# A change to a kernel

A Trainium2 kernel in Tile. Each change is traced through the code before it is run; then its result is given, and at the end why.

## The inputs

The reference program's inputs, by name, type and shape:

~~~text
x: float32 [4, 256, 256]
ctx_1024: float32 [4, 4096, 256]
L0_xattn_Wq1: float32 [256, 512]
L0_xattn_Wk1: float32 [256, 512]
L0_xattn_Wv1: float32 [256, 512]
L0_xattn_Wk2: float32 [256, 512]
L0_xattn_Wv2: float32 [256, 512]
L0_xattn_Wo: float32 [512, 256]
L0_xattn_bo: float32 [256]
L0_attn_ln_w: float32 [256]
L0_attn_ln_b: float32 [256]
L0_attn_r_w1: float32 [256, 128]
L0_attn_r_b1: float32 [128]
L0_attn_r_w2: float32 [128, 1]
L0_attn_r_b2: float32 [1]
L0_attn_Wq: float32 [256, 256]
L0_attn_bq: float32 [256]
L0_attn_Wk: float32 [256, 256]
L0_attn_bk: float32 [256]
L0_attn_Wv: float32 [256, 256]
L0_attn_bv: float32 [256]
L0_attn_Wo: float32 [256, 256]
L0_attn_bo: float32 [256]
L0_attn_in_w: float32 [256, 1024]
L0_attn_conv_w: float32 [512, 4]
L0_attn_conv_b: float32 [512]
L0_attn_xproj_w: float32 [512, 48]
L0_attn_dt_w: float32 [16, 512]
L0_attn_dt_b: float32 [512]
L0_attn_A_log: float32 [512, 16]
L0_attn_Dp: float32 [512]
L0_attn_out_w: float32 [512, 256]
L0_ffn_router_w: float32 [8, 256]
L0_ffn_w_gate: float32 [8, 512, 256]
L0_ffn_w_up: float32 [8, 512, 256]
L0_ffn_w_down: float32 [8, 256, 512]
~~~

## The kernel

This version passes the check below. Parts that the changes do not touch are left out, as marked.

~~~python
from contextlib import ExitStack
import concourse.bass as bass
import concourse.tile as tile
from concourse import mybir
from concourse.masks import make_identity
from concourse._compat import with_exitstack
F32 = mybir.dt.float32
AF = mybir.ActivationFunctionType
ALU = mybir.AluOpType
AX = mybir.AxisListType
PSUM = bass.MemoryType.PSUM
P = 128
B, T, D = 4, 256, 256
S = 4096
NT = B * T // P
KD = D // P
H, HD = 8, 64
INNER = H * HD
NKEY = S + T
NKT = NKEY // P
GK = 1024
NG = (NKEY + GK - 1) // GK
AH, AHD = 16, 16
KTOP = T // 4
NBOT = T - KTOP
DIN, DS, DC, DTR = 512, 16, 4, 16
NDT = DIN // P
NSS = B * NBOT
E, HID = 8, 512
NHC = HID // P
EPS = 1e-5
def bc(ap, axis, n):
    ap = ap.unsqueeze(axis)
    shape = list(ap.shape)
    shape[axis] = n
    return ap.to_broadcast(shape)
@with_exitstack
def perceiver_layer(ctx: ExitStack, tc: tile.TileContext, a: dict, out: bass.AP):
    nc = tc.nc
    const = ctx.enter_context(tc.tile_pool(name="const", bufs=1))
    resid = ctx.enter_context(tc.tile_pool(name="resid", bufs=1))
    small = ctx.enter_context(tc.tile_pool(name="small", bufs=2))
    x_sb = resid.tile([P, NT, D], F32, name="x_sb")
    nc.sync.dma_start(out=x_sb, in_=a["x"].rearrange("b (h p) d -> p (b h) d", p=P))
    ident = const.tile([P, P], F32, name="ident")
    make_identity(nc, ident)
    ones = const.tile([P, P], F32, name="ones")
    nc.gpsimd.memset(ones, 1.0)
    eps_t = const.tile([P, 1], F32, name="eps_t")
    nc.gpsimd.memset(eps_t, EPS)
    def row_bc(name):
        t = const.tile([P, D], F32, name=f"{name}_bc")
        nc.scalar.dma_start(out=t, in_=a[name].partition_broadcast(P))
        return t
    def col(pool, name, n):
        t = pool.tile([P, n], F32, name=f"{name}_col")
        nc.scalar.dma_start(out=t, in_=a[name].rearrange("(c p) -> p c", p=P))
        return t
    def rows(pool, name, n, m, q=None):
        t = pool.tile([P, n, m], F32, name=f"{name}_sb")
        (q or nc.scalar).dma_start(out=t, in_=a[name].rearrange("(c p) m -> p c m", p=P))
        return t
# ... lines 63 to 69 left out
    r_b2 = const.tile([P, 1], F32, name="r_b2_bc")
    nc.scalar.dma_start(out=r_b2, in_=a["r_b2"].partition_broadcast(P))
    def layernorm(dst, src):
        mv = small.tile([P, NT, 2], F32, name="mv")
        for t in range(NT):
            st = small.tile([P, 6], F32, name="st")
            nc.vector.bn_stats(out=st, in_=src[:, t, :])
            nc.vector.bn_aggr(out=mv[:, t, :], in_=st)
        rs = small.tile([P, NT], F32, name="rs")
        nc.scalar.activation(rs, mv[:, :, 1], AF.Sqrt, bias=eps_t)
        nc.vector.reciprocal(rs, rs)
        for t in range(NT):
            nc.vector.tensor_scalar(
                out=dst[:, t, :], in0=src[:, t, :], scalar1=mv[:, t, 0:1],
                scalar2=rs[:, t : t + 1], op0=ALU.subtract, op1=ALU.mult,
            )
    def transpose_tokens(psp, tag, dst, src):
        for c in range(KD):
            for t0 in range(0, NT, 4):
                pt = psp.tile([P, 512], F32, tag=tag, name="ptok")
                for j in range(4):
                    nc.tensor.transpose(
                        pt[:, j * P : (j + 1) * P], src[:, t0 + j, c * P : (c + 1) * P], ident
                    )
                nc.scalar.copy(dst[:, c, t0 * P : (t0 + 4) * P], pt)
    with ExitStack() as s1:
        wp = s1.enter_context(tc.tile_pool(name="xw", bufs=1))
        big = s1.enter_context(tc.tile_pool(name="xbig", bufs=1))
        ktp = s1.enter_context(tc.tile_pool(name="xkt", bufs=2))
        wk = s1.enter_context(tc.tile_pool(name="xwk", bufs=2))
        ps_s = s1.enter_context(tc.tile_pool(name="ps_s", bufs=2, space=PSUM))
        ps_t = s1.enter_context(tc.tile_pool(name="ps_t", bufs=2, space=PSUM))
        ps_o = s1.enter_context(tc.tile_pool(name="ps_o", bufs=1, space=PSUM))
        wq1 = rows(wp, "wq1", KD, INNER)
        wk2 = rows(wp, "wk2", KD, INNER)
        wv2 = rows(wp, "wv2", KD, INNER)
        wk1 = rows(wp, "wk1", KD, INNER)
        wv1 = rows(wp, "wv1", KD, INNER)
        wo = rows(wp, "xwo", NHC, D)
        bo_bc = row_bc("xbo")
        def load_ctx(b):
            t = big.tile([P, KD, S], F32, tag="ctxT", name="ctxT")
            for h in range(2):
                for c in range(KD):
                    cols = slice(h * (S // 2), (h + 1) * (S // 2))
                    nc.sync.dma_start(
                        out=t[:, c, cols], in_=a["ctxT"][b, c * P : (c + 1) * P, cols]
                    )
            return t
        ctxT = load_ctx(0)
        x1T = big.tile([P, KD, NT * P], F32, name="x1T")
        x1 = wk.tile([P, NT, D], F32, tag="oall", name="x1", bufs=1)
        layernorm(x1, x_sb)
        transpose_tokens(ps_t, "pt", x1T, x1)
        nc.gpsimd.tensor_tensor(x_sb, x_sb, bc(bo_bc, 1, NT), ALU.add)
        for b in range(B):
            if b:
                ctxT = load_ctx(b)
            tok = slice(b * T, (b + 1) * T)
            qT = wk.tile([P, H // 2, T], F32, name="qT")
            ps = ps_s.tile([P, GK], F32, tag="s", name="psq")
            for i in range(H // 2):
                for c in range(KD):
                    nc.tensor.matmul(
                        ps[:, i * T : (i + 1) * T], wq1[:, c, i * P : (i + 1) * P],
                        x1T[:, c, tok], start=(c == 0), stop=(c == KD - 1),
                    )
            nc.vector.tensor_scalar_mul(qT.rearrange("p i t -> p (i t)"), ps, HD ** -0.5)
            ao = wk.tile([P, 2, INNER], F32, name="ao")
            for half in range(2):
                hc = slice(half * 256, half * 256 + 256)
                vt = big.tile([P, NKT, 256], F32, tag="vt", name="vt")
                for k0 in range(0, NKT, 4):
                    n = min(4, NKT - k0)
                    ps = ps_s.tile([P, GK], F32, tag="s", name="psv")
                    for k in range(k0, k0 + n):
                        for c in range(KD):
                            if k < S // P:
                                lhsT, rhs = ctxT[:, c, k * P : (k + 1) * P], wv2[:, c, hc]
                            else:
                                t = 2 * b + k - S // P
                                lhsT, rhs = x1T[:, c, t * P : (t + 1) * P], wv1[:, c, hc]
                            nc.tensor.matmul(
                                ps[:, (k - k0) * 256 : (k - k0 + 1) * 256], lhsT, rhs,
                                start=(c == 0), stop=(c == KD - 1),
                            )
                    nc.vector.tensor_copy(
                        vt[:, k0 : k0 + n, :].rearrange("p k d -> p (k d)"), ps[:, : n * 256]
                    )
                nm = wk.tile([P, 2, 4, NG], F32, name="nm")
                ls = wk.tile([P, 2, 4, NG], F32, name="ls")
                oall = wk.tile([P, 2, 4, NG * HD], F32, tag="oall", name="oall", bufs=1)
                def project_keys(hp):
                    kt = ktp.tile([P, NKEY], F32, tag="kt", name="kt")
                    for g in range(NG):
                        w = min(GK, NKEY - g * GK)
                        ps = ps_s.tile([P, GK], F32, tag="s", name="psk")
                        for j in range(0, w, 512):
                            m = min(512, w - j)
                            for c in range(KD):
                                if g * GK < S:
                                    wt, rhs = wk2, ctxT[:, c, g * GK + j : g * GK + j + m]
                                else:
                                    wt, rhs = wk1, x1T[:, c, tok]
                                nc.tensor.matmul(
                                    ps[:, j : j + m], wt[:, c, hp * P : (hp + 1) * P], rhs,
                                    start=(c == 0), stop=(c == KD - 1),
                                )
                        nc.scalar.copy(kt[:, g * GK : g * GK + w], ps[:, :w])
                    return kt
                def scores(hp, qt, g, kt):
                    w = min(GK, NKEY - g * GK)
                    pss = [ps_s.tile([P, GK], F32, tag="s", name=f"pss{j}") for j in range(2)]
                    for c0 in range(0, w, 512):
                        m = min(512, w - c0)
                        for j in range(2):
                            r = slice(j * HD, (j + 1) * HD)
                            nc.tensor.matmul(
                                pss[j][:, c0 : c0 + m], qT[r, hp, qt * P : (qt + 1) * P],
                                kt[r, g * GK + c0 : g * GK + c0 + m], start=True, stop=True,
                            )
                    pr = []
                    for j in range(2):
                        h = (hp % 2) * 2 + j
                        nc.vector.tensor_reduce(
                            out=nm[:, qt, h, g : g + 1], in_=pss[j][:, :w], axis=AX.X,
                            op=ALU.max, negate=True,
                        )
                        p = wk.tile([P, GK], F32, tag=f"p{j}", name=f"p{j}")
                        nc.scalar.activation(
                            p[:, :w], pss[j][:, :w], AF.Exp, bias=nm[:, qt, h, g : g + 1],
                            accum_out=ls[:, qt, h, g : g + 1],
                        )
                        pr.append(p)
                    return pr
                evac = [0]
                def values(hp, qt, g, pr, po):
                    w = min(GK, NKEY - g * GK)
                    blocks = [(j, c0) for j in range(2) for c0 in range(0, w, 512)]
                    def turn(j, c0):
                        n = min(512, w - c0) // P
                        pt = ps_t.tile([P, 512], F32, tag="pt", name="pt")
                        for i in range(n):
                            nc.tensor.transpose(
                                pt[:, i * P : (i + 1) * P],
                                pr[j][:, c0 + i * P : c0 + (i + 1) * P], ident,
                            )
                        st = wk.tile([P, 512], F32, tag="pts", name="pts", bufs=4)
                        evac[0] += 1
                        if evac[0] % 2:
                            nc.vector.tensor_copy(st[:, : n * P], pt[:, : n * P])
                        else:
                            nc.scalar.copy(st[:, : n * P], pt[:, : n * P])
                        return st
                    def multiply(j, c0, st):
                        h = (hp % 2) * 2 + j
                        n = min(512, w - c0) // P
                        for i in range(n):
                            k = (g * GK + c0) // P + i
                            nc.tensor.matmul(
                                po[j][:, g * HD : (g + 1) * HD], st[:, i * P : (i + 1) * P],
                                vt[:, k, h * HD : (h + 1) * HD],
                                start=(c0 == 0 and i == 0), stop=(c0 + (i + 1) * P == w),
                            )
                    held = None
                    for j, c0 in blocks:
                        st = turn(j, c0)
                        if held is not None:
                            multiply(*held)
                        held = (j, c0, st)
                    multiply(*held)
                    if g == NG - 1:
                        for j in range(2):
                            h = (hp % 2) * 2 + j
                            nc.vector.tensor_copy(oall[:, qt, h, :], po[j])
                held = None
                for hp in (2 * half, 2 * half + 1):
                    kt = project_keys(hp)
                    for qt in range(2):
                        po = None
                        for g in range(NG):
                            pr = scores(hp, qt, g, kt)
                            if held is not None:
                                values(*held)
                            if po is None:
                                po = [
                                    ps_o.tile([P, NG * HD], F32, tag=f"o{j}", name=f"po{j}")
                                    for j in range(2)
                                ]
                            held = (hp, qt, g, pr, po)
                values(*held)
                nmf = nm.rearrange("p q h g -> p (q h) g")
                lsf = ls.rearrange("p q h g -> p (q h) g")
                mm = small.tile([P, 8], F32, name="mm")
                nc.vector.tensor_reduce(out=mm, in_=nmf, axis=AX.X, op=ALU.min)
                wg = small.tile([P, 8, NG], F32, name="wg")
                nc.vector.tensor_tensor(wg, bc(mm, 2, NG), nmf, ALU.subtract)
                nc.scalar.activation(wg, wg, AF.Exp)
                lw = small.tile([P, 8, NG], F32, name="lw")
                nc.vector.tensor_tensor(lw, wg, lsf, ALU.mult)
                ll = small.tile([P, 8], F32, name="ll")
                nc.vector.tensor_reduce(out=ll, in_=lw, axis=AX.X, op=ALU.add)
                nc.vector.reciprocal(ll, ll)
                nc.vector.tensor_tensor(wg, wg, bc(ll, 2, NG), ALU.mult)
                of = oall.rearrange("p q h (g d) -> p (q h g) d", g=NG)
                nc.gpsimd.tensor_tensor(
                    of, of, bc(wg.rearrange("p a g -> p (a g)"), 2, HD), ALU.mult
                )
                for qt in range(2):
                    nc.vector.tensor_reduce(
                        out=ao[:, qt, hc].rearrange("p (h d) -> p h d", h=4),
                        in_=oall[:, qt].rearrange("p h (g d) -> p h d g", g=NG),
                        axis=AX.X, op=ALU.add,
                    )
            for qt in range(2):
                pt = ps_t.tile([P, 512], F32, tag="pt", name="pao")
                for i in range(4):
                    nc.tensor.transpose(
                        pt[:, i * P : (i + 1) * P], ao[:, qt, i * P : (i + 1) * P], ident
                    )
                aoT = wk.tile([P, 512], F32, name="aoT")
                nc.scalar.copy(aoT, pt)
                ps = ps_s.tile([P, GK], F32, tag="s", name="psx")
                for i in range(4):
                    nc.tensor.matmul(
                        ps[:, :D], aoT[:, i * P : (i + 1) * P], wo[:, i, :],
                        start=(i == 0), stop=(i == 3),
                    )
                t = 2 * b + qt
                nc.vector.tensor_tensor(x_sb[:, t, :], x_sb[:, t, :], ps[:, :D], ALU.add)
    w2p = ctx.enter_context(tc.tile_pool(name="w2p", bufs=1))
# ... lines 301 to 311 left out
    dt_w = w2p.tile([DTR, DIN], F32, name="dt_w_sb")
# ... lines 313 to 318 left out
    with ExitStack() as s2:
        keep = s2.enter_context(tc.tile_pool(name="keep", bufs=1))
        ps_a = s2.enter_context(tc.tile_pool(name="ps_a", bufs=2, space=PSUM))
        ps_b = s2.enter_context(tc.tile_pool(name="ps_b", bufs=2, space=PSUM))
        ps_y = s2.enter_context(tc.tile_pool(name="ps_y", bufs=2, space=PSUM))
        uT = keep.tile([P, KD, NSS], F32, name="uT")
        aT = keep.tile([P, KD, B * KTOP], F32, name="aT")
        permT = keep.tile([P, NT, T], F32, name="permT")
        dsort = keep.tile([P, NT, D], F32, name="dsort")
        with tc.tile_pool(name="gate", bufs=1) as gp:
            xn = gp.tile([P, NT, D], F32, name="xn")
            layernorm(xn, x_sb)
            nc.gpsimd.tensor_tensor(x_sb, x_sb, xn, ALU.add)
            xn2 = gp.tile([P, NT, D], F32, name="xn2")
# ... lines 333 to 335 left out
            xnT = gp.tile([P, KD, NT * P], F32, name="xnT")
            transpose_tokens(ps_b, "b", xnT, xn2)
            hT = gp.tile([P, NT * P], F32, name="hT")
            ps = ps_a.tile([P, 2, 512], F32, tag="a", name="psh")
# ... lines 340 to 348 left out
            w2b = gp.tile([P, P], F32, name="w2b")
            nc.vector.tensor_copy(w2b, r_w2[:, 0, :].to_broadcast([P, P]))
            srow = gp.tile([P, B, T], F32, name="srow")
            ps = ps_a.tile([P, 2, 512], F32, tag="a", name="pssc")
# ... lines 353 to 359 left out
            diag = gp.tile([P, NT, P], F32, name="diag")
# ... lines 361 to 363 left out
            scol = gp.tile([P, B, 2], F32, name="scol")
# ... lines 365 to 367 left out
            rank = gp.tile([P, B, 2], F32, name="rank")
            for h in range(2):
                lower = gp.tile([P, T], F32, tag="lower", name="lower", bufs=2)
# ... lines 371 to 376 left out
                gt = gp.tile([P, B, T], F32, tag="gt", name="gt", bufs=2)
                eq = gp.tile([P, B, T], F32, tag="eq", name="eq", bufs=2)
# ... lines 379 to 383 left out
            top = gp.tile([P, B, 2], F32, name="top")
# ... lines 385 to 387 left out
            tri = gp.tile([P, P], F32, name="tri")
# ... lines 389 to 392 left out
            ps = ps_b.tile([P, 512], F32, tag="b", name="psn")
# ... lines 394 to 397 left out
            cnt = gp.tile([P, B, 2], F32, name="cnt")
            nc.vector.tensor_copy(cnt.rearrange("p b h -> p (b h)"), ps[:, 0:NT])
            nc.vector.tensor_tensor(cnt[:, :, 1], cnt[:, :, 1], ps[:, NT : NT + B], ALU.add)
            tokid = gp.tile([P, B, 2], F32, name="tokid")
# ... lines 402 to 405 left out
            low = gp.tile([P, B, 2], F32, name="low")
            nc.vector.tensor_tensor(low, tokid, cnt, ALU.subtract)
            pos = gp.tile([P, B, 2], F32, name="pos")
# ... lines 409 to 412 left out
            posid = gp.tile([P, T], F32, name="posid")
# ... lines 414 to 417 left out
            perm = gp.tile([P, NT, T], F32, name="perm")
# ... lines 419 to 421 left out
            for b in range(B):
                ps = ps_b.tile([P, 512], F32, tag="b", name="psg")
# ... lines 424 to 433 left out
                pt = ps_b.tile([P, 512], F32, tag="b", name="pspt")
# ... lines 435 to 443 left out
        with tc.tile_pool(name="att", bufs=1) as ap_, tc.tile_pool(name="att2", bufs=2) as ap2:
            hm1 = ap_.tile([P, 8], F32, name="hm1")
            hmask = ap_.tile([P, 8], F32, name="hmask")
# ... lines 447 to 454 left out
            qa = ap_.tile([P, KD, T], F32, name="qa")
            ka = ap_.tile([P, KD, T], F32, name="ka")
            for dst, wt, bias, s in ((qa, awq, bq, AHD ** -0.5), (ka, awk, bk, 1.0)):
                ps = ps_b.tile([P, 512], F32, tag="b", name="psqk")
# ... lines 459 to 470 left out
            for b in range(B):
                v = ap_.tile([P, AH // 2, 2, AHD], F32, name=f"vbd{b}")
                nc.gpsimd.memset(v, 0.0)
                ps = ps_b.tile([P, 512], F32, tag="b", name="psva")
# ... lines 475 to 490 left out
            for bp in range(B // 2):
                ps = ps_a.tile([P, 2, 512], F32, tag="a", name="psas")
                for j in range(2):
                    b = 2 * bp + j
                    for m in range(KD):
                        kbd = ap2.tile([P, 8, KTOP], F32, tag="kbd", name="kbd")
# ... lines 497 to 506 left out
                mx = ap2.tile([P, AH], F32, name="amx")
                nc.vector.tensor_reduce(out=mx, in_=sv, axis=AX.X, op=ALU.max)
                pa = ap2.tile([P, AH, KTOP], F32, name="pa")
                nc.vector.tensor_tensor(pa, sv, bc(mx, 2, KTOP), ALU.subtract)
                nc.scalar.activation(pa, pa, AF.Exp)
                sm = ap2.tile([P, AH], F32, name="asm")
                nc.vector.tensor_reduce(out=sm, in_=pa, axis=AX.X, op=ALU.add)
                nc.vector.reciprocal(sm, sm)
                pt = ps_a.tile([P, 2, 512], F32, tag="a", name="psat")
# ... lines 516 to 521 left out
                paT = ap2.tile([P, AH // 2, P], F32, name="paT")
# ... lines 523 to 525 left out
                po = ps_b.tile([P, 512], F32, tag="b", name="psao")
# ... lines 527 to 534 left out
                oa = ap2.tile([P, AH, AHD], F32, name="oa")
# ... lines 536 to 539 left out
                pt = ps_b.tile([P, 512], F32, tag="b", name="psoT")
# ... lines 541 to 544 left out
                oaT = ap2.tile([P, KD, P], F32, name="oaT")
                nc.scalar.copy(oaT.rearrange("p c q -> p (c q)"), pt[:, : KD * P])
                for j in range(2):
                    b = 2 * bp + j
                    pd = ps_b.tile([P, 512], F32, tag="b", name="psad")
# ... lines 550 to 558 left out
        with ExitStack() as s3:
            sp = s3.enter_context(tc.tile_pool(name="ssm", bufs=1))
            xc = sp.tile([P, NDT, NSS], F32, name="xc")
            zs = sp.tile([P, NDT, NSS], F32, name="zs")
            delta = sp.tile([P, NDT, NSS], F32, name="delta")
            projT = sp.tile([DTR + 2 * DS, NSS], F32, name="projT")
            sel = sp.tile([DTR + 2 * DS, 2 * DS, P], F32, name="sel")
# ... lines 566 to 570 left out
            HS = NSS // 2
            def halves(t):
                return t.rearrange("p (n m) -> p n m", n=2)
            with tc.tile_pool(name="pre", bufs=2) as pre:
                def in_proj(m):
                    ps = ps_a.tile([P, 2, 512], F32, tag="a", name="psin")
                    for n in range(2):
                        for c in range(KD):
                            nc.tensor.matmul(
                                ps[:, n, :HS], in_w[:, c, m * P : (m + 1) * P],
                                uT[:, c, n * HS : (n + 1) * HS],
                                start=(c == 0), stop=(c == KD - 1),
                            )
                    return ps
                for m in range(NDT):
                    ps = in_proj(m)
                    xi = pre.tile([P, B, DC - 1 + NBOT], F32, name="xi")
# ... lines 588 to 592 left out
                    acc = pre.tile([P, B, NBOT], F32, name="acc")
# ... lines 594 to 608 left out
                ps = ps_a.tile([P, 2, 512], F32, tag="a", name="pspr")
# ... lines 610 to 617 left out
                ev = pre.tile([P, NDT, NSS], F32, name="ev", bufs=1)
                for m in range(NDT):
                    ps = ps_a.tile([P, 2, 512], F32, tag="a", name="psdt")
# ... lines 621 to 635 left out
            bcp = s3.enter_context(tc.tile_pool(name="bcp", bufs=1))
            grp = s3.enter_context(tc.tile_pool(name="grp", bufs=2))
            SG = 4
            for bh in range(2):
                cols = slice(bh * HS, (bh + 1) * HS)
                bcs = []
                for o, name in ((0, "bb"), (DS, "cb")):
                    t = bcp.tile([P, DS, HS], F32, name=name)
                    for s in range(0, DS, 2):
                        ps = ps_a.tile([P, 2, 512], F32, tag="a", name="psbc")
# ... lines 646 to 653 left out
                for m in range(NDT):
                    du = grp.tile([P, HS], F32, name="du")
                    nc.vector.tensor_tensor(du, delta[:, m, cols], xc[:, m, cols], ALU.mult)
                    py = ps_y.tile([P, 512], F32, tag="y", name="py")
                    for s0 in range(0, DS, SG):
                        da = grp.tile([P, SG, HS], F32, name="da")
# ... lines 660 to 667 left out
                        db = grp.tile([P, SG, HS], F32, name="db")
# ... lines 669 to 671 left out
                        hs = grp.tile([P, SG, HS], F32, name="hs")
# ... lines 673 to 684 left out
                    yv = grp.tile([P, HS], F32, name="yv", bufs=1)
# ... lines 686 to 690 left out
                for b in (2 * bh, 2 * bh + 1):
                    for q, n in ((0, P), (1, NBOT - P)):
                        pd = ps_b.tile([P, 512], F32, tag="b", name="pssd")
# ... lines 694 to 700 left out
                    for h in range(2):
                        pd = ps_b.tile([P, 512], F32, tag="b", name="psback")
# ... lines 703 to 710 left out
    with ExitStack() as s4:
        fp = s4.enter_context(tc.tile_pool(name="ffn", bufs=1))
        fw = s4.enter_context(tc.tile_pool(name="ffw", bufs=3))
        fk = s4.enter_context(tc.tile_pool(name="ffk", bufs=3))
        ps_g = s4.enter_context(tc.tile_pool(name="ps_g", bufs=2, space=PSUM))
        ps_u = s4.enter_context(tc.tile_pool(name="ps_u", bufs=2, space=PSUM))
        ps_d = s4.enter_context(tc.tile_pool(name="ps_d", bufs=3, space=PSUM))
        def load_expert(e):
            ts = []
            for name, n, m in (("gateT", KD, HID), ("upT", KD, HID), ("downT", NHC, D)):
                t = fw.tile([P, n, m], F32, tag=name, name=name)
                nc.sync.dma_start(out=t, in_=a[name][e].rearrange("(c p) m -> p c m", p=P))
                ts.append(t)
            return ts
        experts = [load_expert(0)]
        routerT = rows(fp, "routerT", KD, E, nc.sync)
        x4T = fp.tile([P, KD, NT * P], F32, name="x4T")
        x4 = fp.tile([P, NT, D], F32, name="x4")
        layernorm(x4, x_sb)
        transpose_tokens(ps_d, "d", x4T, x4)
        lg = fp.tile([P, NT, E], F32, name="lg")
        ps = ps_d.tile([P, 512], F32, tag="d", name="pslg")
# ... lines 733 to 739 left out
        before = fp.tile([P, E, E], F32, name="before")
# ... lines 741 to 745 left out
        comb = fp.tile([P, NT, E], F32, name="comb")
        rk = fp.tile([P, NT, E], F32, name="rk")
        for t in range(NT):
            gt = fk.tile([P, E, E], F32, name="gt8")
            eq = fk.tile([P, E, E], F32, name="eq8")
# ... lines 751 to 757 left out
        mx = fp.tile([P, NT], F32, name="fmx")
# ... lines 759 to 762 left out
        sm = fp.tile([P, NT], F32, name="fsm")
# ... lines 764 to 767 left out
        for e in range(E):
# ... lines 769 to 771 left out
            hT = fp.tile([P, NHC, NT * P], F32, tag="hT", name="hTe", bufs=2)
            for n in range(2):
                nn = slice(n * 512, (n + 1) * 512)
                for m in range(NHC):
                    pg = ps_g.tile([P, 512], F32, tag="g", name="pg")
                    pu = ps_u.tile([P, 512], F32, tag="u", name="pu")
# ... lines 778 to 783 left out
                    sg = fk.tile([P, 512], F32, name="sg")
                    nc.scalar.activation(sg, pg, AF.Silu)
                    nc.vector.tensor_tensor(hT[:, m, nn], sg, pu, ALU.mult)
            for t in range(NT):
                pd = ps_d.tile([P, 512], F32, tag="d", name="pde")
# ... lines 789 to 818 left out
def kernel(**inputs):
# ... lines 820 to 824 left out
    for name, v in _layout({k: np.asarray(v) for k, v in inputs.items()}).items():
        v = np.ascontiguousarray(v)
        arrays[f"in_{name}"] = v
        args[name] = nc.dram_tensor(
            f"in_{name}", v.shape, mybir.dt.from_np(v.dtype), kind="ExternalInput"
        ).ap()
    out = nc.dram_tensor("out", (B, T, D), F32, kind="ExternalOutput").ap()
# ... lines 832 to 835 left out
~~~

## The check

Each version is built for the chip and then run in the instruction-level simulator with its race detector on. The run must end, and the outputs must be finite and agree with the reference within bounds. A version can fail by a data race, a semaphore race, a deadlock, NaN or inf, wrong values, a read of memory that it has not written, or a refusal by the build. The simulator fills memory that was never written with NaN and refuses most reads of bytes that still belong to an earlier tile. Tile gives a tile its slot at its first write; tiles of one tag take their slots in the order in which the code first writes them, while other ready work may be reordered; a deadlock over slots is found when the kernel is built.

## Change 1, to the kernel above

~~~diff
--- before.py
+++ after.py
@@ -17,9 +17,6 @@
 H, HD = 8, 64
 INNER = H * HD
 NKEY = S + T
-NKT = NKEY // P
-GK = 1024
-NG = (NKEY + GK - 1) // GK
 AH, AHD = 16, 16
 KTOP = T // 4
 NBOT = T - KTOP
@@ -92,211 +89,264 @@
                         pt[:, j * P : (j + 1) * P], src[:, t0 + j, c * P : (c + 1) * P], ident
                     )
                 nc.scalar.copy(dst[:, c, t0 * P : (t0 + 4) * P], pt)
+    QK = NKEY // 4
+    SQ = S // 4
+    CK = 512
+    NCH = S // CK
+    OFF = 149
+    PIECES = ((0, 363), (363, 875), (875, QK))
+    NHP = H // 2
+    NG = B * NHP
+    NJ = QK // 32
     with ExitStack() as s1:
-        wp = s1.enter_context(tc.tile_pool(name="xw", bufs=1))
-        big = s1.enter_context(tc.tile_pool(name="xbig", bufs=1))
-        ktp = s1.enter_context(tc.tile_pool(name="xkt", bufs=2))
+        xs = s1.enter_context(tc.tile_pool(name="xs", bufs=1))
+        ctp = s1.enter_context(tc.tile_pool(name="xctx", bufs=4))
         wk = s1.enter_context(tc.tile_pool(name="xwk", bufs=2))
-        ps_s = s1.enter_context(tc.tile_pool(name="ps_s", bufs=2, space=PSUM))
-        ps_t = s1.enter_context(tc.tile_pool(name="ps_t", bufs=2, space=PSUM))
+        ps_s = s1.enter_context(tc.tile_pool(name="ps_s", bufs=1, space=PSUM))
         ps_o = s1.enter_context(tc.tile_pool(name="ps_o", bufs=1, space=PSUM))
-        wq1 = rows(wp, "wq1", KD, INNER)
-        wk2 = rows(wp, "wk2", KD, INNER)
-        wv2 = rows(wp, "wv2", KD, INNER)
-        wk1 = rows(wp, "wk1", KD, INNER)
-        wv1 = rows(wp, "wv1", KD, INNER)
-        wo = rows(wp, "xwo", NHC, D)
+        ps_m = s1.enter_context(tc.tile_pool(name="ps_m", bufs=1, space=PSUM))
+        def load_weights(G):
+            hp = G % NHP
+            t = wk.tile([P, 5, KD, P], F32, tag="wh", name="wh")
+            for i, name in enumerate(("wq1", "wk2", "wv2", "wk1", "wv1")):
+                nc.sync.dma_start(
+                    out=t[:, i],
+                    in_=a[name].rearrange("(c p) m -> p c m", p=P)[:, :, hp * P : (hp + 1) * P],
+                )
+            return t
+        def load_ctx(b, g):
+            t = ctp.tile([P, KD, CK], F32, tag="ctx", name="ctx")
+            nc.sync.dma_start(
+                out=t,
+                in_=a["ctxT"][b].rearrange("(c p) k -> p c k", p=P)[:, :, g * CK : (g + 1) * CK],
+            )
+            return t
+        weights = {0: load_weights(0)}
+        wo = xs.tile([P, NHC, D], F32, name="xwo_sb")
         bo_bc = row_bc("xbo")
-        def load_ctx(b):
-            t = big.tile([P, KD, S], F32, tag="ctxT", name="ctxT")
-            for h in range(2):
-                for c in range(KD):
-                    cols = slice(h * (S // 2), (h + 1) * (S // 2))
-                    nc.sync.dma_start(
-                        out=t[:, c, cols], in_=a["ctxT"][b, c * P : (c + 1) * P, cols]
-                    )
-            return t
-        ctxT = load_ctx(0)
-        x1T = big.tile([P, KD, NT * P], F32, name="x1T")
-        x1 = wk.tile([P, NT, D], F32, tag="oall", name="x1", bufs=1)
+        x1T = xs.tile([P, KD, NT * P], F32, name="x1T")
+        x1 = wk.tile([P, NT, D], F32, tag="pt0", name="x1")
         layernorm(x1, x_sb)
-        transpose_tokens(ps_t, "pt", x1T, x1)
+        transpose_tokens(ps_m, "m", x1T, x1)
         nc.gpsimd.tensor_tensor(x_sb, x_sb, bc(bo_bc, 1, NT), ALU.add)
-        for b in range(B):
-            if b:
-                ctxT = load_ctx(b)
-            tok = slice(b * T, (b + 1) * T)
-            qT = wk.tile([P, H // 2, T], F32, name="qT")
-            ps = ps_s.tile([P, GK], F32, tag="s", name="psq")
-            for i in range(H // 2):
+        dm = xs.tile([P, 32], F32, name="dm")
+        nc.vector.tensor_reduce(
+            out=dm, in_=ident.rearrange("p (c i) -> p i c", c=4), axis=AX.X, op=ALU.add
+        )
+        kts, qTs, vts, sus, sps, nbs, pts, pos, aos, lss = ({} for _ in range(10))
+        m2s, nms = {}, {}
+        def keys_out(G, k0, ps):
+            n = ps.shape[1] // 4
+            nc.scalar.copy(
+                kts[G][:, :, k0 : k0 + n].rearrange("p q (k i) -> p q k i", i=32),
+                ps.rearrange("p (k q i) -> p q k i", q=4, i=32),
+            )
+        def k_chunk(G, g):
+            b = G // NHP
+            if g == 0:
+                kts[G] = wk.tile([P, 4, QK], F32, tag="kt", name="kt")
+            ct = load_ctx(b, g)
+            ps = ps_m.tile([P, 512], F32, tag="m", name="psk")
+            for c in range(KD):
+                nc.tensor.matmul(
+                    ps, weights[G][:, 1, c, :], ct[:, c, :],
+                    start=(c == 0), stop=(c == KD - 1),
+                )
+            keys_out(G, g * (CK // 4), ps)
+        def k_self(G):
+            tok = slice(G // NHP * T, (G // NHP + 1) * T)
+            ps = ps_m.tile([P, 512], F32, tag="m", name="psks")
+            for i, w in ((0, 3), (1, 0)):
                 for c in range(KD):
                     nc.tensor.matmul(
-                        ps[:, i * T : (i + 1) * T], wq1[:, c, i * P : (i + 1) * P],
-                        x1T[:, c, tok], start=(c == 0), stop=(c == KD - 1),
-                    )
-            nc.vector.tensor_scalar_mul(qT.rearrange("p i t -> p (i t)"), ps, HD ** -0.5)
-            ao = wk.tile([P, 2, INNER], F32, name="ao")
+                        ps[:, i * T : (i + 1) * T], weights[G][:, w, c, :], x1T[:, c, tok],
+                        start=(c == 0), stop=(c == KD - 1),
+                    )
+            keys_out(G, SQ, ps[:, :T])
+            qTs[G] = wk.tile([P, T], F32, tag="qT", name="qT")
+            nc.scalar.activation(qTs[G], ps[:, T:], AF.Copy, scale=HD ** -0.5)
+        def v_chunk(G, g):
+            b = G // NHP
+            n = 4 if g < NCH else 2
+            v = wk.tile([P, 4, P], F32, tag="v", name="v", bufs=NCH + 1)
+            ps = ps_m.tile([P, 512], F32, tag="m", name="psv")
+            if g < NCH:
+                ct = load_ctx(b, g)
+            for i in range(n):
+                for c in range(KD):
+                    if g < NCH:
+                        lhsT, w = ct[:, c, i * P : (i + 1) * P], 2
+                    else:
+                        lhsT, w = x1T[:, c, b * T + i * P : b * T + (i + 1) * P], 4
+                    nc.tensor.matmul(
+                        ps[:, i * P : (i + 1) * P], lhsT, weights[G][:, w, c, :],
+                        start=(c == 0), stop=(c == KD - 1),
+                    )
+            nc.scalar.copy(
+                v[:, :n, :].rearrange("p k d -> p (k d)"), ps[:, : n * P]
+            )
+            vts[G, g] = v
+        def scores(n):
+            G, s = divmod(n, 8)
+            sus[n] = [
+                ps_s.tile([P, 3 * 512], F32, tag=f"s{j}", name=f"su{j}") for j in range(2)
+            ]
+            for lo, hi in PIECES:
+                for q in range(4):
+                    for j in range(2):
+                        r = slice(j * HD, (j + 1) * HD)
+                        nc.tensor.matmul(
+                            sus[n][j][q * 32 : (q + 1) * 32, OFF + lo : OFF + hi],
+                            qTs[G][r, s * 32 : (s + 1) * 32], kts[G][r, q, lo:hi],
+                            start=True, stop=True,
+                        )
+        def copy_max(n):
+            nms[n] = wk.tile([P, 2], F32, tag="nm", name="nm")
+            sps[n] = [
+                wk.tile([P, QK], F32, tag=f"sp{j}", name=f"sp{j}") for j in range(2)
+            ]
+            for j in range(2):
+                nc.vector.tensor_scalar(
+                    out=sps[n][j], in0=sus[n][j][:, OFF : OFF + QK], scalar1=1.0, scalar2=None,
+                    op0=ALU.mult, op1=ALU.max, accum_out=nms[n][:, j : j + 1],
+                )
+        def stat_turn(n):
+            st = sus[n][1][:2, OFF + QK : OFF + QK + P]
+            nc.tensor.transpose(st, nms[n], ident)
+            m2s[n] = wk.tile([2, 32], F32, tag="m2", name="m2")
+            nc.vector.tensor_reduce(
+                out=m2s[n], in_=st.rearrange("p (q i) -> p i q", q=4), axis=AX.X, op=ALU.max,
+                negate=True,
+            )
+        def stat_back(n):
+            st = sus[n][1][:, OFF + QK + P : OFF + QK + P + 2]
+            for q in range(4):
+                nc.tensor.matmul(
+                    st[q * 32 : (q + 1) * 32, :], m2s[n], ident[:2, :2], start=True, stop=True,
+                )
+            nbs[n] = wk.tile([P, 2], F32, tag="nb", name="nb")
+            nc.vector.tensor_copy(nbs[n], st)
+        def exps(n):
+            G, s = divmod(n, 8)
+            b, hp = divmod(G, NHP)
+            if n % 32 == 0:
+                lss[b] = wk.tile([P, NHP, 8, 2], F32, tag="ls", name="ls")
+            for j in range(2):
+                nc.scalar.activation(
+                    sps[n][j], sps[n][j], AF.Exp, bias=nbs[n][:, j : j + 1],
+                    accum_out=lss[b][:, hp, s, j : j + 1],
+                )
+        def turn(n, j):
+            m, i = divmod(n, 4)
+            if i == 0:
+                pts[m, j] = wk.tile([P, 4, QK], F32, tag=f"pt{j}", name=f"pt{j}")
+            nc.vector.transpose(pts[m, j][:, i, :], sps[n][j])
+        def values(m, j0, j1):
+            if j0 == 0:
+                pos[m] = ps_o.tile([P, P], F32, tag="o", name="po")
+            for k in range(j0, j1):
+                for j in range(2):
+                    nc.tensor.matmul(
+                        pos[m][j * HD : (j + 1) * HD, :],
+                        vts[m // 2, k // 4][:, k % 4, j * HD : (j + 1) * HD],
+                        pts[m, j][:, :, k * 32 : (k + 1) * 32],
+                        start=(k == 0), stop=(k == NJ - 1),
+                    )
+            if j1 == NJ:
+                G, half = divmod(m, 2)
+                b, hp = divmod(G, NHP)
+                if m % 8 == 0:
+                    aos[b] = wk.tile([P, NHP, T], F32, tag="ao", name="ao", bufs=1)
+                nc.vector.tensor_copy(aos[b][:, hp, half * P : (half + 1) * P], pos[m])
+                if m % 8 == 7:
+                    later.extend(finish_batch(b))
+        def finish_batch(b):
+            def sums():
+                ps = ps_m.tile([P, 512], F32, tag="m", name="psl")
+                nc.tensor.matmul(
+                    ps[:32, :64], dm, lss[b].rearrange("p h s j -> p (h s j)"),
+                    start=True, stop=True,
+                )
+                rl = wk.tile([32, NHP, 8, 2], F32, tag="rl", name="rl", bufs=1)
+                nc.vector.reciprocal(rl.rearrange("p h s j -> p (h s j)"), ps[:32, :64])
+                lss[b] = rl
+            def scale(hp):
+                dg = wk.tile([32, 2, 8, 32], F32, tag="dg", name="dg", bufs=1)
+                for j in range(2):
+                    nc.gpsimd.tensor_tensor(
+                        dg[:, j], bc(lss[b][:, hp, :, j], 2, 32), bc(dm[:32, :], 1, 8), ALU.mult
+                    )
+                ps = ps_m.tile([P, 512], F32, tag="m", name="psr")
+                for j in range(2):
+                    nc.tensor.matmul(
+                        ps[j * HD : (j + 1) * HD, :T], ones[:32, :HD],
+                        dg[:, j].rearrange("p s i -> p (s i)"), start=True, stop=True,
+                    )
+                nc.vector.tensor_tensor(aos[b][:, hp, :], aos[b][:, hp, :], ps[:, :T], ALU.mult)
+            def project(half):
+                ps = ps_m.tile([P, 512], F32, tag="m", name="psx")
+                for hp in range(NHP):
+                    nc.tensor.matmul(
+                        ps[:, :D], aos[b][:, hp, half * P : (half + 1) * P], wo[:, hp, :],
+                        start=(hp == 0), stop=(hp == NHP - 1),
+                    )
+                t = 2 * b + half
+                nc.vector.tensor_tensor(x_sb[:, t, :], x_sb[:, t, :], ps[:, :D], ALU.add)
+            yield sums
+            for hp in range(NHP):
+                yield lambda hp=hp: scale(hp)
             for half in range(2):
-                hc = slice(half * 256, half * 256 + 256)
-                vt = big.tile([P, NKT, 256], F32, tag="vt", name="vt")
-                for k0 in range(0, NKT, 4):
-                    n = min(4, NKT - k0)
-                    ps = ps_s.tile([P, GK], F32, tag="s", name="psv")
-                    for k in range(k0, k0 + n):
-                        for c in range(KD):
-                            if k < S // P:
-                                lhsT, rhs = ctxT[:, c, k * P : (k + 1) * P], wv2[:, c, hc]
-                            else:
-                                t = 2 * b + k - S // P
-                                lhsT, rhs = x1T[:, c, t * P : (t + 1) * P], wv1[:, c, hc]
-                            nc.tensor.matmul(
-                                ps[:, (k - k0) * 256 : (k - k0 + 1) * 256], lhsT, rhs,
-                                start=(c == 0), stop=(c == KD - 1),
-                            )
-                    nc.vector.tensor_copy(
-                        vt[:, k0 : k0 + n, :].rearrange("p k d -> p (k d)"), ps[:, : n * 256]
-                    )
-                nm = wk.tile([P, 2, 4, NG], F32, name="nm")
-                ls = wk.tile([P, 2, 4, NG], F32, name="ls")
-                oall = wk.tile([P, 2, 4, NG * HD], F32, tag="oall", name="oall", bufs=1)
-                def project_keys(hp):
-                    kt = ktp.tile([P, NKEY], F32, tag="kt", name="kt")
-                    for g in range(NG):
-                        w = min(GK, NKEY - g * GK)
-                        ps = ps_s.tile([P, GK], F32, tag="s", name="psk")
-                        for j in range(0, w, 512):
-                            m = min(512, w - j)
-                            for c in range(KD):
-                                if g * GK < S:
-                                    wt, rhs = wk2, ctxT[:, c, g * GK + j : g * GK + j + m]
-                                else:
-                                    wt, rhs = wk1, x1T[:, c, tok]
-                                nc.tensor.matmul(
-                                    ps[:, j : j + m], wt[:, c, hp * P : (hp + 1) * P], rhs,
-                                    start=(c == 0), stop=(c == KD - 1),
-                                )
-                        nc.scalar.copy(kt[:, g * GK : g * GK + w], ps[:, :w])
-                    return kt
-                def scores(hp, qt, g, kt):
-                    w = min(GK, NKEY - g * GK)
-                    pss = [ps_s.tile([P, GK], F32, tag="s", name=f"pss{j}") for j in range(2)]
-                    for c0 in range(0, w, 512):
-                        m = min(512, w - c0)
-                        for j in range(2):
-                            r = slice(j * HD, (j + 1) * HD)
-                            nc.tensor.matmul(
-                                pss[j][:, c0 : c0 + m], qT[r, hp, qt * P : (qt + 1) * P],
-                                kt[r, g * GK + c0 : g * GK + c0 + m], start=True, stop=True,
-                            )
-                    pr = []
-                    for j in range(2):
-                        h = (hp % 2) * 2 + j
-                        nc.vector.tensor_reduce(
-                            out=nm[:, qt, h, g : g + 1], in_=pss[j][:, :w], axis=AX.X,
-                            op=ALU.max, negate=True,
-                        )
-                        p = wk.tile([P, GK], F32, tag=f"p{j}", name=f"p{j}")
-                        nc.scalar.activation(
-                            p[:, :w], pss[j][:, :w], AF.Exp, bias=nm[:, qt, h, g : g + 1],
-                            accum_out=ls[:, qt, h, g : g + 1],
-                        )
-                        pr.append(p)
-                    return pr
-                evac = [0]
-                def values(hp, qt, g, pr, po):
-                    w = min(GK, NKEY - g * GK)
-                    blocks = [(j, c0) for j in range(2) for c0 in range(0, w, 512)]
-                    def turn(j, c0):
-                        n = min(512, w - c0) // P
-                        pt = ps_t.tile([P, 512], F32, tag="pt", name="pt")
-                        for i in range(n):
-                            nc.tensor.transpose(
-                                pt[:, i * P : (i + 1) * P],
-                                pr[j][:, c0 + i * P : c0 + (i + 1) * P], ident,
-                            )
-                        st = wk.tile([P, 512], F32, tag="pts", name="pts", bufs=4)
-                        evac[0] += 1
-                        if evac[0] % 2:
-                            nc.vector.tensor_copy(st[:, : n * P], pt[:, : n * P])
-                        else:
-                            nc.scalar.copy(st[:, : n * P], pt[:, : n * P])
-                        return st
-                    def multiply(j, c0, st):
-                        h = (hp % 2) * 2 + j
-                        n = min(512, w - c0) // P
-                        for i in range(n):
-                            k = (g * GK + c0) // P + i
-                            nc.tensor.matmul(
-                                po[j][:, g * HD : (g + 1) * HD], st[:, i * P : (i + 1) * P],
-                                vt[:, k, h * HD : (h + 1) * HD],
-                                start=(c0 == 0 and i == 0), stop=(c0 + (i + 1) * P == w),
-                            )
-                    held = None
-                    for j, c0 in blocks:
-                        st = turn(j, c0)
-                        if held is not None:
-                            multiply(*held)
-                        held = (j, c0, st)
-                    multiply(*held)
-                    if g == NG - 1:
-                        for j in range(2):
-                            h = (hp % 2) * 2 + j
-                            nc.vector.tensor_copy(oall[:, qt, h, :], po[j])
-                held = None
-                for hp in (2 * half, 2 * half + 1):
-                    kt = project_keys(hp)
-                    for qt in range(2):
-                        po = None
-                        for g in range(NG):
-                            pr = scores(hp, qt, g, kt)
-                            if held is not None:
-                                values(*held)
-                            if po is None:
-                                po = [
-                                    ps_o.tile([P, NG * HD], F32, tag=f"o{j}", name=f"po{j}")
-                                    for j in range(2)
-                                ]
-                            held = (hp, qt, g, pr, po)
-                values(*held)
-                nmf = nm.rearrange("p q h g -> p (q h) g")
-                lsf = ls.rearrange("p q h g -> p (q h) g")
-                mm = small.tile([P, 8], F32, name="mm")
-                nc.vector.tensor_reduce(out=mm, in_=nmf, axis=AX.X, op=ALU.min)
-                wg = small.tile([P, 8, NG], F32, name="wg")
-                nc.vector.tensor_tensor(wg, bc(mm, 2, NG), nmf, ALU.subtract)
-                nc.scalar.activation(wg, wg, AF.Exp)
-                lw = small.tile([P, 8, NG], F32, name="lw")
-                nc.vector.tensor_tensor(lw, wg, lsf, ALU.mult)
-                ll = small.tile([P, 8], F32, name="ll")
-                nc.vector.tensor_reduce(out=ll, in_=lw, axis=AX.X, op=ALU.add)
-                nc.vector.reciprocal(ll, ll)
-                nc.vector.tensor_tensor(wg, wg, bc(ll, 2, NG), ALU.mult)
-                of = oall.rearrange("p q h (g d) -> p (q h g) d", g=NG)
-                nc.gpsimd.tensor_tensor(
-                    of, of, bc(wg.rearrange("p a g -> p (a g)"), 2, HD), ALU.mult
-                )
-                for qt in range(2):
-                    nc.vector.tensor_reduce(
-                        out=ao[:, qt, hc].rearrange("p (h d) -> p h d", h=4),
-                        in_=oall[:, qt].rearrange("p h (g d) -> p h d g", g=NG),
-                        axis=AX.X, op=ALU.add,
-                    )
-            for qt in range(2):
-                pt = ps_t.tile([P, 512], F32, tag="pt", name="pao")
-                for i in range(4):
-                    nc.tensor.transpose(
-                        pt[:, i * P : (i + 1) * P], ao[:, qt, i * P : (i + 1) * P], ident
-                    )
-                aoT = wk.tile([P, 512], F32, name="aoT")
-                nc.scalar.copy(aoT, pt)
-                ps = ps_s.tile([P, GK], F32, tag="s", name="psx")
-                for i in range(4):
-                    nc.tensor.matmul(
-                        ps[:, :D], aoT[:, i * P : (i + 1) * P], wo[:, i, :],
-                        start=(i == 0), stop=(i == 3),
-                    )
-                t = 2 * b + qt
-                nc.vector.tensor_tensor(x_sb[:, t, :], x_sb[:, t, :], ps[:, :D], ALU.add)
+                yield lambda half=half: project(half)
+        later = []
+        with tc.manual_schedule():
+            for g in range(NCH):
+                k_chunk(0, g)
+            k_self(0)
+            nc.sync.dma_start(out=wo, in_=a["xwo"].rearrange("(c p) m -> p c m", p=P))
+            N = 8 * NG
+            for n in range(N + 5):
+                G, s = divmod(n, 8)
+                if n < N:
+                    scores(n)
+                if 1 <= n <= N:
+                    exps(n - 1)
+                if n < N:
+                    copy_max(n)
+                chunks = []
+                if s == 0 and G + 1 < NG:
+                    weights[G + 1] = load_weights(G + 1)
+                    chunks = [lambda: k_chunk(G + 1, 0), lambda: k_chunk(G + 1, 1)]
+                elif 1 <= s <= 4 and G < NG:
+                    chunks = [lambda: v_chunk(G, 2 * s - 2), lambda: v_chunk(G, 2 * s - 1)]
+                    if s == 4:
+                        chunks.append(lambda: v_chunk(G, NCH))
+                elif s >= 5 and G + 1 < NG:
+                    chunks = [
+                        lambda: k_chunk(G + 1, 2 * s - 8), lambda: k_chunk(G + 1, 2 * s - 7)
+                    ]
+                    if s == 7:
+                        chunks.append(lambda: k_self(G + 1))
+                m, p = divmod(n - 5, 4)
+                if n >= 5:
+                    values(m, 8 * p, 8 * p + 4)
+                if chunks:
+                    chunks[0]()
+                if n >= 5:
+                    values(m, 8 * p + 4, 8 * p + 8 if p < 3 else NJ)
+                if n < N:
+                    stat_turn(n)
+                if 1 <= n <= N:
+                    turn(n - 1, 0)
+                for f in chunks[1:]:
+                    f()
+                if n < N:
+                    stat_back(n)
+                if 1 <= n <= N:
+                    turn(n - 1, 1)
+                for _ in range(min(2, len(later))):
+                    later.pop(0)()
+            for f in later:
+                f()
     w2p = ctx.enter_context(tc.tile_pool(name="w2p", bufs=1))
     awq = rows(w2p, "awq", KD, D)
     awk = rows(w2p, "awk", KD, D)
~~~

### Trace

1. The hunks, in order.
 - Globals `NKT`, `GK`, `NG` go; `QK=1088`, `SQ=1024`, `CK=512`, `NCH=8`, `NHP=4`, a local `NG=16`, `NJ=34` arrive.
 - Pools: `xs`, `xctx` (bufs 4), `xwk` (bufs 2), and one-slot PSUM pools `ps_s`, `ps_o`, `ps_m`.
 - Weights load per head pair (tag `wh`); context loads in 512-key chunks (tag `ctx`); `x1` moves to tag `pt0`; a new `dm`.
 - New functions for keys, values, scores, maximum, exponent, block transpose, multiplication and batch finish touch tags `kt`, `qT`, `v`, `s0/s1`, `sp0/1`, `nm`, `m2`, `nb`, `ls`, `pt0/1`, `o`, `ao`, `rl`, `dg`, `m`.
 - A loop of 133 trips runs under `tc.manual_schedule()`.

2. PSUM space. `su0` and `su1` take `3 * 512` fp32 each, three banks apiece; `o` and `m` take one each: 6+1+1 = 8, exactly the eight banks. Score pieces land at 149..512, 512..1024 and 1024..1237, so none crosses a bank. The statistics use 1237..1365 and 1365..1367, inside the third bank (1024..1536).

3. SBUF growth. The old scope's main tiles: weights 24576, `xbig` 75776, `kt` 34816, `xwk` 55936, giving 191104 bytes. The new ones: `xs` 12416, `ctx` 16384, `wh` 10240, `pt` 4×17408=69632, `kt` 34816, `qT` 2048, `v` 9×2048=18432, `sp` 17408, `ao` 4096, `dg` 2048, plus about 1200 for the small ones: about 188.7 thousand. The old `small` tags `mm`, `wg`, `lw`, `ll` vanish too. Demand falls.

4. Key layout. `keys_out` views a chunk as `p (k q i)` and writes `kts[G][:, :, k0 : k0 + n]`. For 512 columns n=128; key 128k+32q+i goes to quarter q, position k0+32k+i. Chunk 7 ends at 1024. `k_self` passes `ps[:, :T]`, n=64, filling 1024..1088. Every byte of `kt` is written before `scores` of that group reads it.

5. Does the block transpose match `v`? Score row 32q+i' holds query i' against quarter q. Column block kk and lane ik is key 128kk+32q+ik. VectorE transposes 32×32 blocks independently, as the Trainium skill's Vector page states, so partition 32q+ik, column 32kk+i' results: exactly key row 32q+ik of block kk. `values` pairs `[:, :, k * 32 : (k + 1) * 32]` (128 by 4×32 queries) with `vts[m // 2, k // 4][:, k % 4, ...]`. The layouts agree.

6. Maximum. `copy_max` reads 1088 columns of PSUM into `sp` and writes a maximum per partition through `accum_out`, with `op1=ALU.max` as the reducing operation. All 1088 were written by the three pieces over four quadrants. `stat_turn` makes [2,128]; the reduce over q with `negate=True` makes `m2` [2,32]; `stat_back` computes `m2.T @ I` into each quadrant, so each row gets the negated maximum of its query over all four quarters. `exps` needs no rescaling between quarters.

7. Do different row tiles write one bank together? Scores for j=0 use rows 0..63 into `su0`, for j=1 rows 64..127 into `su1`: different banks. The K=2 `stat_back` matmuls enter `su1`'s third bank after transpose, reduce and `m2`, which need `nm`, which needs both copies of finished scores. The data chain separates the row tiles and also keeps VectorE's reads from TensorE's writes. Column starts are 0/32/64/96, the positions the skill's TensorE page lists.

8. `has_written`. In `o`, the j=0 group starts in quadrants 0-1 and j=1 in 2-3; each starts at k=0 and ends at k=33. The skill's PSUM page makes groups in different quadrants independent, and no other tile lives in that bank. In `m`, the column ranges with `start` each finish before the next starts.

9. Slots of the score chain, trip n. `scores(n)` needs `su` released; its last reader is the `nbs` copy of trip n-1. `sps[n]` is first written in `copy_max(n)`; `sps[n-2]` was last read by `turn(n-2, 1)` in trip n-1. Tags `nm`, `m2` and `nb` have two slots and are at most one trip late. At n=0 neither `exps` nor `turn` runs; at n=128 they finish tile 127.

10. `pt` slots. `pts[m]` is written in trips 4m+1..4m+4 and read by `values` in trips 4m+5..4m+8. `pts[m+2]` is first written in trip 4m+9, after that. `x1` occupies one earlier slot and its readers precede the loop.

11. `v` has nine slots, and group G+1 starts writing in trip 8G+9, while the second half of G is still reading. Is a slot taken too soon? That trip has m=2G+1, p=0. `values(m, 0, 4)` reads chunk 0, then `chunks[0]()` writes the new chunk 0; `values(m, 4, 8)` reads chunk 1, then the new chunk 1 is written. At p=3, `values(m, 24, 28)` frees chunk 6, then `values(m, 28, 34)` frees 7 and 8 before their successors. The halves of `values` are split so that each old chunk's last read stands before its successor's write, so no cycle forms.

12. First reads of `v`: chunks 0..8 of G are made in trips 8G+1..8G+4, and `values` for G starts in 8G+5. Chunk 8 fills only blocks 0 and 1; k=32,33 read only those.

13. `kt`, `qT`, `wh`. Group G+1's keys come at s=0 (0,1), s=5 (2,3), s=6 (4,5) and s=7 (6,7, self). `kts[G-1]` was last read in trip 8G-1, before the s=0 write. `weights[G-1]` ends with `v_chunk(G-1, 8)` in trip 8G-4. The lambdas read `G` and `s` in the same trip that makes them, so late binding is harmless.

14. `ctx` and `m`. Each context tile and each `m` bank is filled and consumed within one function call in program order; a later call waits only on earlier ones. The sync queue's loads therefore wait on nothing issued later.

15. Batch finish. Trip 32b+36 extends `later` with seven items; two per trip gives sums and scale 0, scales 1-2, scale 3 and project 0, project 1 in trip 32b+39. The next `ao` is first written in trip 32b+40, so its single slot is free. For b=3 the extension is in trip 132, the last; the closing `for f in later` runs the rest.

16. Normalisation. `dm[p,i]` is 1 where p mod 32 = i, so `sums` adds the four quarters. `lss[b]` holds all 32 (hp, s) pairs by trip 32b+32. `scale` builds diagonal blocks in 32 partitions and the `ones[:32, :HD]` matmul spreads the reciprocal over 64 rows, at column 32s+i. `ao` row 64j+d of `hp` is INNER index 128hp+64j+d, matching `wo[:, hp, :]`. GpSimd touches only SBUF here.

17. Unseen matters. `_layout` and the body of `kernel` are partly left out, so a use of the removed globals there cannot be judged. The Trainium skill does not say the builder's terms for an `accum_out` maximum or an fp32 block transpose.

18. Weighing. No slot cycle, unwritten read or layout mismatch appears. The riskiest access is the `v` slot taken over mid-trip, closed by `values(m, 8 * p, 8 * p + 4)` standing before `chunks[0]()`. The remaining risk is a refusal of an operand form, such as the maximum accumulator or the 64-row by 32-column matmuls. The forecast is that the version passes.

Verdict before the run: it passes the check (chance of passing: 76 in 100).

### Result

The version passed the check. It also gave the right result on a Trainium2 chip.

## Why change 1 passed

A near version deadlocked:

~~~text
DeadlockException: Deadlock detected!
Tile ao_3592 (needed by I-3593, InstTensorCopy from kernel.py::260) is waiting for a slot of tag 'ao' (without tag= or offset=, a tile's tag is its name) of pool 'xwk' (bufs=1); all of that tag's slots are held by ao_885.
Tile ctx_3848 (needed by I-3849, InstDMACopy from kernel.py::119) is waiting for a slot of tag 'ctx' (without tag= or offset=, a tile's tag is its name) of pool 'xctx' (bufs=4); all of that tag's slots are held by ctx_3662, ctx_3688, ctx_3756, ctx_3781.
If the tiles on a line above must be live at the same time, raise bufs= for their tag or give some of them another tag.
  line 882, in kernel: with tile.TileContext(nc) as tc:
~~~

From that version to this one:

~~~diff
--- before.py
+++ after.py
@@ -344,5 +344,5 @@
                 if 1 <= n <= N:
                     turn(n - 1, 1)
-                if later:
+                for _ in range(min(2, len(later))):
                     later.pop(0)()
             for f in later:
~~~

The tightest place is the single `ao` slot. `values` extends `later` when `m % 8 == 7` and `j1 == NJ`, which is trip 32b+36. `finish_batch` gives seven items: `sums`, four `scale`, two `project`. The next `ao` is first written when m = 8(b+1) reaches p = 3, in trip 32b+40, inside `values`, before that trip's pops.

With `for _ in range(min(2, len(later)))` the seven items are issued in trips 32b+36 to 32b+39, so `project(1)`, the last reader of the old `ao`, precedes the new write. With `if later:` only four are out by then: `sums` and `scale` 0 to 2. `scale(3)` and both `project` calls, which still read the old `ao`, stand later in the order. The copy then waits for a slot that only later work frees.

The message names this pair: the TensorCopy needs `ao_3592`, and `ao_885` holds the only slot. The `ctx` line is likely a consequence: its consumers stand behind the stalled work.

The rule, from the code and the message: with `bufs=1`, under `tc.manual_schedule()`, every reader of the old tile that is on the engine of the next tile's first write, or that depends on work behind that write, must be issued before that write. The deadlock came at build time, so that version gave no program. This version passed the simulator and, separately, a chip run.

The trace in hindsight. The forecast was right. Step 15 decided it: seven items at two per trip end in trip 32b+39, and the next `ao` is written in 32b+40; both recount correctly, as does the last extension in trip 132. The slot counts of steps 9 to 13 and the byte sums of step 3 also hold. Step 18 ranked the `v` slot as riskiest, though the near version broke at `ao`; step 15 had closed that. The result settles the doubts of steps 17 and 18: the build accepts the maximum through `accum_out`, the fp32 block transpose and the 64-row by 32-column matmuls. Step 17 rested on left-out lines, which did no harm here.

To carry over. When deferred work is drained a few items per trip under a manual schedule, count the trip of the last deferred reader of a one-slot tile against the trip, and the place in it, of the next tile's first write.
